# A change to a kernel

A Trainium2 kernel in raw Bass. Each change is traced through the code before it is run; then its result is given, and at the end why.

## The inputs

From the reference program:

~~~python
kernel_name = 'mk_xattn_ffn_d1_seqx_r8_8a40aa'
~~~

The reference program's inputs, by name, type and shape:

~~~text
x: float32 [4, 256, 128]
ctx_768: float32 [4, 256, 96]
L0_xattn_q_w: float32 [128, 128]
L0_xattn_q_b: float32 [128]
L0_xattn_kv_w: float32 [96, 256]
L0_xattn_kv_b: float32 [256]
L0_xattn_proj_w: float32 [128, 128]
L0_xattn_proj_b: float32 [128]
L0_ffn_ln1_w: float32 [128]
L0_ffn_ln2_w: float32 [128]
L0_ffn_Wq: float32 [128, 128]
L0_ffn_bq: float32 [128]
L0_ffn_Wk: float32 [128, 32]
L0_ffn_bk: float32 [32]
L0_ffn_Wv: float32 [128, 32]
L0_ffn_bv: float32 [32]
L0_ffn_qn_w: float32 [8]
L0_ffn_kn_w: float32 [8]
L0_ffn_Wg: float32 [8, 8]
L0_ffn_bg: float32 [8]
L0_ffn_Wo: float32 [128, 128]
L0_ffn_bo: float32 [128]
L0_ffn_Wr: float32 [128, 8]
L0_ffn_br: float32 [8]
L0_ffn_W1: float32 [8, 128, 512]
L0_ffn_b1: float32 [8, 512]
L0_ffn_W2: float32 [8, 256, 128]
L0_ffn_b2: float32 [8, 128]
~~~

## The kernel

This version passes the check below. Parts that the changes do not touch are left out, as marked.

~~~python
import numpy as np
import concourse.bass as bass
from concourse import mybir
from contextlib import ExitStack
B, T, C = 4, 256, 128
CD = 96
H, HD = 16, 8
G = 4
E, HID = 8, 256
P = 128
TT = T // P
NT = B * TT
QKV = C + 2 * G * HD
NPART = 3
ROWS = NPART * NPART * HD
KROWS = 96
RING = 3
PRING = 4
# ... lines 19 to 30 stand in the diff
    ctx = ExitStack()
    with ctx:
        def sb(name, shape, dt=fp32):
            return ctx.enter_context(nc.sbuf_tensor(name, shape, dt))
        def ps(name, cols):
            return ctx.enter_context(nc.psum_tensor(name, [P, cols], fp32))
        def sem(name):
            return ctx.enter_context(nc.semaphore(name))
        X = sb("X", [P, NT, C])
        CT = sb("CT", [CD, B * T])
        COL = sb("COL", [P, NCOL])
        ROW = sb("ROW", [P, NROW])
        WQ, WK, WV = sb("WQ", [C, C]), sb("WK", [CD, C]), sb("WV", [CD, C])
        WP, WQKV = sb("WP", [C, C]), sb("WQKV", [C, QKV])
# ... lines 45 to 51 stand in the diff
        TRIB = sb("TRIB", [P, 4, P], bf16)
        ROPE = sb("ROPE", [P, TT, 2, HD])
        REV = sb("REV", [P, E])
        NEGHALF = sb("NEGHALF", [P, 64])
# ... lines 56 to 66 stand in the diff
        XN = sb("XN", [P, TT, C])
# ... lines 68 to 78 left out
        EX = [sb(f"EX{i}", [P, 4 * T]) for i in range(PRING)]
# ... lines 80 to 96 left out
        QN = sb("QN", [P, TT, NH2 * HD])
# ... lines 98 to 127 stand in the diff
        pool_step = sem("pool_step")
        act_step = sem("act_step")
        scores = sem("scores")
        probs = sem("probs")
        masked = sem("masked")
        pv = sem("pv")
        mx_scores = sem("mx_scores")
        mx_taken = sem("mx_taken")
# ... lines 136 to 153 left out
        o_sb = sem("o_sb")
# ... lines 155 to 175 left out
        xp = sem("xp")
        ss3 = sem("ss3")
        rstd3 = sem("rstd3")
        h2 = sem("h2")
        h2_t = sem("h2_t")
        h2t = sem("h2t")
        lg_ps = sem("lg_ps")
# ... lines 183 to 191 stand in the diff
        def has(i, n=NE):
# ... lines 193 to 195 left out
        BOTH = {"o_sb": 1, "o_t": 2, "on_t": 3}
        def at(step, k, i):
            for table, first, n in ((AT1, 0, B), (AT2, B, B), (BOTH, 0, NE)):
# ... lines 199 to 204 stand in the diff
            if e < B:
                u, q, half = k // 4, k // 2 % 2, k % 2
                return range(4 * u + 2 * half, 4 * u + 2 * half + 2), q, T
# ... lines 208 to 211 left out
        def banks_before(e):
            return sum(nbanks(i) for i in range(e))
# ... lines 214 to 216 left out
        def _(sp):
# ... lines 218 to 228 left out
            def stack(e):
# ... lines 230 to 239 left out
                sp.dma_start(QA[e % RING][0:ROWS, :, :].rearrange("p h t -> p (h t)"),
                             q_rows[e].rearrange("i j (d h) t -> (i j d) (h t)", h=H)).then_inc(stacked[e % RING], 16)
                sp.wait_ge(k_out, 16 * NPART * (e + 1))
                sp.dma_start(KA[e % RING][0:ROWS, 0:nk, :].rearrange("p h t -> p (h t)"),
                             k_e.rearrange("i j (d h) t -> (i j d) (h t)", h=nk)).then_inc(stacked[e % RING], 16)
            for k in range(SLOTS):
                if has(k, B):
# ... lines 247 to 258 stand in the diff
            def link(ins):
                n[0] += 1
                ins.then_inc(pool_step, 1)
                pool.wait_ge(pool_step, n[0])
# ... lines 263 to 293 left out
            pool.wait_ge(ld["tri"], 16)
            for j in range(4):
                pool.tensor_copy(TRIB[:, j, :], TRI[:, :]).then_inc(cst, 1)
            pool.wait_ge(ld["x0"], 16)
            pool.wait_ge(ld["x1"], 16)
# ... lines 299 to 306 stand in the diff
                    pool.wait_ge(hz, b)
# ... lines 308 to 317 stand in the diff
                pool.wait_ge(qkvs, b + 1)
# ... lines 319 to 322 left out
                if b >= RING:
                    pool.wait_ge(pv, BEATS * (B + b - RING + 1))
# ... lines 325 to 329 left out
            def rms3(b):
# ... lines 331 to 333 left out
                rsqrt(SS3[:, 1, :], SS3[:, 0, :], TT, 1.0 / C, 1e-6).then_inc(rstd3, 1)
            def causal(e, i):
                u, kt = i // 2, i % 2
                w = T if kt == 0 else P
                g = BEATS * e + i
                pool.wait_ge(probs, g + 1)
# ... lines 340 to 345 stand in the diff
                        ln1_rstd(k)
                    if B <= k - 2 < NE:
# ... lines 348 to 357 left out
                    if b is not None:
                        ln2_rstd(b)
# ... lines 360 to 368 stand in the diff
            def link(ins):
                n[0] += 1
                ins.then_inc(act_step, 1)
                act.wait_ge(act_step, n[0])
            act.dma_start(ID[:, :], ident).then_inc(ld["id"], 16)
            act.dma_start(WQ[:, :], wq).then_inc(ld["wqk"], 16)
            act.dma_start(ROW[:, :], rows.broadcast_to([P, NROW])).then_inc(ld["rows"], 16)
            act.dma_start(TRI[:, :], tri).then_inc(ld["tri"], 16)
            act.dma_start(WP[:, :], wp).then_inc(ld["wp"], 16)
            act.dma_start(WQKV[:, :], wqkv).then_inc(ld["wqkv"], 16)
            act.dma_start(ROPE[:, :, :, :], rope).then_inc(ld["rope"], 16)
            act.dma_start(WG[:, :], wg).then_inc(ld["wg"], 16)
# ... lines 381 to 387 stand in the diff
                if e:
                    act.wait_ge(q_out, 16 * NPART * e)
                    act.wait_ge(k_out, 16 * NPART * e)
                act.wait_ge(qkf, e + 1)
# ... lines 392 to 397 stand in the diff
                    act.wait_ge(part1, e)
            for k in range(SLOTS):
                for i in range(BEATS):
# ... lines 401 to 413 left out
                    if i == 1 and has(k, B):
# ... lines 415 to 419 left out
                        act.activation(QKF[:, 1, :], MS[:, T:2 * T], ACT.Identity,
                                       bias=COL[:, C_KB:C_KB + 1]).then_inc(qkf, 1)
# ... lines 422 to 429 left out
                    if b is not None:
# ... lines 431 to 433 left out
                        act.activation(QKF[0:G * HD, 1, :], MS[0:G * HD, T:2 * T], ACT.Copy,
                                       scale=COL[0:G * HD, C_KN:C_KN + 1]).then_inc(qkf, 1)
                        split(b + 4)
                    b = at("wo", k, i)
                    if b is not None:
                        act.wait_ge(xp, b + 1)
# ... lines 440 to 452 stand in the diff
                        act.wait_ge(pv, BEATS * (b + 1))
                        if b:
                            act.wait_ge(o_t, b)
                        act.activation(OS[:, :], O[:, :], ACT.Copy).then_inc(o_sb, 1)
                    b = at("on_t", k, i)
                    if b is not None:
# ... lines 459 to 464 left out
                        act.activation(ONT[:, :], MS[:, 0:T], ACT.Copy).then_inc(ont, 1)
                    b = at("gate", k, i)
                    if b is not None:
# ... lines 468 to 473 stand in the diff
                        if k > 1:
                            act.wait_ge(m_rows[(k - 2) % RING], 32 * ring_uses(k - 2))
                        act.activation(MTS[:, :], MSB[0:2 * TT * H, 0:P], ACT.Copy).then_inc(mts, 1)
                        act.wait_ge(mts, k)
                        for part in range(2):
# ... lines 479 to 495 stand in the diff
            def link(ins):
                n[0] += 1
                ins.then_inc(dve_step, 1)
                dve.wait_ge(dve_step, n[0])
# ... lines 500 to 506 left out
            def maxima(e, k):
# ... lines 508 to 512 left out
                dve.tensor_reduce(out=NEGM[:, q, heads[0]:heads[-1] + 1],
                                  in_=MX[g % 2][:, 0:len(heads) * w].rearrange("p (h t) -> p h t", t=w),
                                  axis=AX.X, op=ALU.max, negate=True).then_inc(mx_taken, 1)
            def values(b):
# ... lines 517 to 521 left out
                for s in range(2):
                    for t in range(TT):
                        last = dve.tensor_tensor(
                            VA[b % RING][:, t, :, 8 * s:8 * s + 8]
                            .rearrange("p (r s j) c -> p r s j c", s=2, j=4)[:, :, s, :, :],
                            MS[:, C * t:C * t + C].rearrange("p (r s j c) -> p r s j c", s=2, j=4, c=HD)[:, :, s, :, :],
# ... lines 528 to 533 stand in the diff
                        b = k
# ... lines 535 to 537 left out
                        statistics(X[:, TT * b:TT * b + TT, :], ST, MV1).then_inc(mv1, 1)
# ... lines 539 to 553 left out
                    if b is not None:
# ... lines 555 to 572 left out
                        dve.tensor_reduce(out=SSQ[:, :], in_=SQ[:, :, :].rearrange("p t (c h) -> p t h c", c=HD),
                                          axis=AX.X, op=ALU.add).then_inc(ssq, 1)
# ... lines 575 to 589 left out
                        dve.tensor_tensor(QN[:, :, C:C + G * HD].rearrange("p t (c h) -> p t c h", c=HD),
                                          ROT[:, :, :, H:NH2],
                                          rq_[:, :, None, H:NH2].broadcast_to([P, TT, HD, G]), ALU.mult).then_inc(qn, 1)
                    b = at("wo", k, i)
                    if b is not None:
                        dve.wait_ge(wo_ps, b + 1)
                        dve.wait_ge(z_ready, b + 1)
                        if b:
# ... lines 598 to 612 stand in the diff
                        dve.wait_ge(lg_ps, b + 1)
                        link(dve.tensor_tensor(LG[:, :, :], MS[:, 0:TT * E].rearrange("p (t e) -> p t e", t=TT),
                                               ROW[:, None, R_BR:R_BR + E].broadcast_to([P, TT, E]), ALU.add))
# ... lines 616 to 657 left out
                    if b is not None:
# ... lines 659 to 661 left out
                        dve.scalar_tensor_tensor(GT[:, :], TH[:, :], 1.0, ONT[:, :], ALU.add, ALU.mult)                            .then_inc(gated, 1)
                    if i == 6 and has(k - 1):
                        dve.wait_ge(mx_taken, banks_before(k))
                        if k > 1:
                            dve.wait_ge(m_t, k - 1)
# ... lines 667 to 702 stand in the diff
            def take_misc(reader, count):
# ... lines 704 to 706 left out
            def mm(out_, lhsT, rhs, start=True, stop=True, **kw):
                return nc.tensor.matmul(out_, lhsT, rhs, start=start, stop=stop, **kw)
            def transposes(done, src, w=C):
                for t in range(TT):
                    last = nc.tensor.transpose(MS[:, P * t:P * t + P], src[:, t, :], ID[:, :])
                last.then_inc(done, 1)
# ... lines 713 to 753 left out
            def pv_beat(e, i):
# ... lines 755 to 766 left out
                else:
                    pe.wait_ge(masked, g - BEATS * B + 1)
                w, q0 = (T, 0) if e < B or kt == 0 else (P, P)
                for j in range(4):
                    V_ = VA[e % RING][:, kt, 4 * u + j, :] if e < B else VB[(e - B) % RING][:, kt, u, :]
                    last = mm(O[32 * j:32 * j + 32, T * r + q0:T * r + q0 + w], V_,
# ... lines 773 to 778 stand in the diff
                    steps = ([lambda: score_beat(k - 2, i)] if has(k - 2) else []) \
                        + ([lambda: pv_beat(g // BEATS, g % BEATS)] if 0 <= g < BEATS * NE else [])
# ... lines 781 to 829 left out
                    b = at("wo", k, i)
                    if b is not None:
# ... lines 832 to 838 stand in the diff
                    b = at("h2_t", k, i)
# ... lines 840 to 846 stand in the diff
                            pe.wait_ge(ld["wr"], 16)
# ... lines 848 to 854 stand in the diff
                        take_misc(on, b + 1)
                        pe.wait_ge(o_sb, b + 1)
# ... lines 857 to 879 left out
                    if b is not None:
# ... lines 881 to 884 left out
                        mm(MS[:, 0:T], WG[:, :], ONT[:, :]).then_inc(gate_ps, 1)
                    if i == 6 and has(k - 1):
                        take_misc(mts, k)
                        pe.wait_ge(mhl, k)
                        if k == 1:
# ... lines 890 to 939 stand in the diff
    c, s = np.cos(f).astype(np.float32), np.sin(f).astype(np.float32)
    return np.stack([np.concatenate([c, c], 1), np.concatenate([-s, s], 1)], 1)
def layout(x, ctx_768, L0_xattn_q_w, L0_xattn_q_b, L0_xattn_kv_w, L0_xattn_kv_b, L0_xattn_proj_w,
# ... lines 943 to 955 left out
    cols = np.zeros((P, NCOL), f)
    cols[:, C_QB] = flat(by_column(L0_xattn_q_b))
    cols[:, C_KB] = flat(by_column(L0_xattn_kv_b[:C]))
    cols[:, C_LN1] = L0_ffn_ln1_w
    cols[:, C_LN2] = L0_ffn_ln2_w
# ... lines 961 to 967 stand in the diff
    for h in range(H):
        wg[HD * h:HD * h + HD, HD * h:HD * h + HD] = L0_ffn_Wg
    ii = np.arange(P)
    d = {
# ... lines 972 to 975 left out
        "wp": by_quadrant(L0_xattn_proj_w),
        "wqkv": joint(L0_ffn_Wq, L0_ffn_Wk, L0_ffn_Wv),
# ... lines 978 to 988 stand in the diff
    return {k: np.ascontiguousarray(v) for k, v in d.items()}
def program(nc, shapes):
    aps = [nc.dram_tensor(f"in_{k}", s, d, kind="ExternalInput").ap() for k, s, d in shapes]
    bf16 = mybir.dt.bfloat16
# ... lines 993 to 1000 stand in the diff
    arrays = layout(**{k: np.asarray(v) for k, v in inputs.items()})
# ... lines 1002 to 1005 left out
~~~

## The check

Each version is built for the chip and then run in the instruction-level simulator with its race detector on. The run must end, and the outputs must be finite and agree with the reference within bounds. A version can fail by a data race, a semaphore race, a deadlock, NaN or inf, wrong values, a read of memory that it has not written, or a refusal by the build. The simulator fills memory that was never written with NaN and refuses most reads of bytes that still belong to an earlier tile. The race detector takes semaphore waits and drains, with what follows from them, as order. Queue order serves between TensorE's matmuls and transposes, except in the row-tile case below; on another engine it does not order a compute instruction's write after an earlier compute instruction's read, whatever the distance. It also counts as data races, when nothing orders them, two engines on one PSUM bank and 32-partition quadrant, reads included; two matmuls from different row tiles of one tiling mode into one bank and quadrant; and two Pool instructions in which different Q7 cores both read or both write the same 16 partitions, the cores being counted from each operand's start partition. A wait on an engine's compute instruction covers its earlier compute instructions. Most reads of SBUF or PSUM bytes last written under another tensor's name are refused, padding included.

## Change 1, to the kernel above

~~~diff
--- before.py
+++ after.py
@@ -19,12 +19,20 @@
 UNITS, BEATS = 4, 8
 SCALE = HD ** -0.5
 NEWTON = 3
-C_QB, C_KB, C_LN1, C_LN2, C_QN, C_KN, C_BG, C_B1 = 0, 1, 2, 3, 4, 5, 6, 7
-NCOL = C_B1 + E * 4
+GROUPS = 2
+GT_ = NT // GROUPS
+ET = GT_ + E - 1
+NET = GROUPS * ET
+BIAS = 2 * HID + C
+SKIP = 1 << 20
+C_QB, C_KB, C_LN1, C_LN2, C_QN, C_KN, C_BG, C_P = 0, 1, 2, 3, 4, 5, 6, 7
+NCOL = C_P + 1
+N_I, N_IP, N_BEF = 0, P, 2 * P
+NNUM = N_BEF + E * E
 R_VB, R_PB, R_BQKV, R_BO, R_BR = 0, C, 2 * C, 2 * C + QKV, 3 * C + QKV
 NROW = R_BR + E
-def tuned(nc, x, ctxT, cols, rows, wq, wk, wv, wp, wqkv, wg, wo, wr, w1, w2, b2, ident, tri, rope,
-          revs, ones_row, zero_row, q_rows, k_rows, k2_rows, out):
+def tuned(nc, x, ctxT, cols, rows, wq, wk, wv, wp, wqkv, wg, wo, wr, w1, w2, bias, ident, tri, rope,
+          revs, numbers, ones_row, zero_row, q_rows, k_rows, k2_rows, h_rows, out):
     i32 = mybir.dt.int32
     fp32, bf16 = mybir.dt.float32, mybir.dt.bfloat16
     ALU, ACT, AX = mybir.AluOpType, mybir.ActivationFunctionType, mybir.AxisListType
@@ -45,7 +53,9 @@
         WG, WO, WR = sb("WG", [C, C]), sb("WO", [C, C]), sb("WR", [C, E])
         W1 = sb("W1", [C, E, 2 * HID])
         W2 = sb("W2", [P, E, 2, C])
-        B2 = sb("B2", [E, C])
+        BF = sb("BF", [E, BIAS])
+        BPT = sb("BPT", [E, NPART, BIAS], bf16)
+        BROW = sb("BROW", [KROWS, E * BIAS], bf16)
         ID = sb("ID", [P, P])
         IDB = sb("IDB", [P, P], bf16)
         TRI = sb("TRI", [P, P])
@@ -56,11 +66,14 @@
         QBS = sb("QBS", [P, 1])
         QNS = sb("QNS", [P, 1])
         BGH = sb("BGH", [P, 1])
+        NUM = sb("NUM", [P, NNUM])
+        BEFB = sb("BEFB", [P, P], bf16)
+        ONEB = sb("ONEB", [P, P], bf16)
         XB = sb("XB", [P, NT, C])
         X1 = sb("X1", [P, NT, C])
-        Z = sb("Z", [P, NT, C])
+        Z = sb("Z", [P, TT, C])
         ZB = sb("ZB", [P, NT, C])
-        RR = sb("RR", [P, NT, C])
+        HR = sb("HR", [P, NT, 2, C])
         MV1 = sb("MV1", [P, TT, 2])
         ST = sb("ST", [P, TT, 6])
         SM1 = sb("SM1", [P, 8, TT])
@@ -98,30 +111,49 @@
         TH = sb("TH", [C, T])
         GT = sb("GT", [C, T])
         XP = sb("XP", [P, TT, C])
-        SQX = sb("SQX", [P, TT, C])
         SS3 = sb("SS3", [P, 4, TT])
-        H2 = sb("H2", [P, TT, C])
-        H2T = sb("H2T", [C, B * T])
+        H2T = sb("H2T", [C, T])
         LG = sb("LG", [P, TT, E])
         MXL = sb("MXL", [P, 2, TT])
         EQ = sb("EQ", [P, TT, E])
-        OH = sb("OH", [P, NT, E])
-        OHT = sb("OHT", [E, B * T])
-        SG = [sb(f"SG{i}", [P, 4 * P]) for i in range(2)]
-        AC = [sb(f"AC{i}", [P, 2, 4 * P]) for i in range(2)]
+        OH = sb("OH", [P, NT, E], bf16)
+        CNT = sb("CNT", [P, E])
+        OVER = sb("OVER", [P, E, GT_])
+        TILES = sb("TILES", [P, E])
+        BEFT = sb("BEFT", [P, E, E])
+        FIRST = sb("FIRST", [P, E])
+        AFTER = sb("AFTER", [P, ET, E - 1])
+        EJ = sb("EJ", [P, ET])
+        EJI = [sb(f"EJI{i}", [1, ET], i32) for i in range(GROUPS)]
+        PICK = sb("PICK", [P, 2, GT_, E])
+        RANK = sb("RANK", [P, 2, GT_])
+        PAST = sb("PAST", [P, GT_, GT_ - 1])
+        SLOT = sb("SLOT", [P, 3, GT_])
+        INROW = sb("INROW", [P, GT_, P], bf16)
+        INTILE = sb("INTILE", [P, GT_, 3, ET], bf16)
+        IDS = sb("IDS", [P, 3, ET])
+        IDF = sb("IDF", [P, 2, ET])
+        IDX = [sb(f"IDX{i}", [P, 2, ET], mybir.dt.uint32) for i in range(GROUPS)]
+        GR = sb("GR", [P, ET, 2 * C])
+        HJ = [sb(f"HJ{i}", [C, P]) for i in range(2)]
+        TJ = [sb(f"TJ{i}", [P, HID]) for i in range(2)]
+        AJ = [sb(f"AJ{i}", [P, HID]) for i in range(2)]
+        AT = [sb(f"AT{i}", [P, HID]) for i in range(2)]
         S = [ps(f"S{i}", 1024) for i in range(2)]
         MXX = ps("MXX", 1024)
         MX = [MXX[:, 512 * i:512 * i + 512] for i in range(2)]
         O = ps("O", 512)
         MS = ps("MS", 512)
         MSB = MS[:, :].bitcast(bf16)
-        OHP = O[:, :]
-        U = [S[0], S[1], MXX]
-        Y = [O, MS]
+        U = [S[0][:, 512 * i:512 * i + 512] for i in range(2)]
+        TA = [S[1][:, HID * i:HID * i + HID] for i in range(2)]
+        TRJ = [S[1][:, 512 + P * i:512 + P * i + P] for i in range(2)]
+        Y = [S[1][:, 768 + C * i:768 + C * i + C] for i in range(2)]
         ld = {k: sem(f"ld_{k}") for k in ("x0", "x1", "ctx", "cols", "rows", "id", "wqk", "wv", "wp", "wqkv",
-                                          "tri", "rope", "wg", "wo", "wr", "w1", "w2", "b2", "rev", "pad")}
+                                          "tri", "rope", "wg", "wo", "wr", "w1", "w2", "bias", "rev", "num", "pad")}
         cst = sem("constants_ready")
-        ocst = sem("scaled_wo_ready")
+        route_cst = sem("route_cst")
+        bias_rows = sem("bias_rows")
         xb_ready = sem("xb_ready")
         va_zero = sem("va_zero")
         dve_step = sem("dve_step")
@@ -183,9 +215,23 @@
         oh = sem("oh")
         z_ready = sem("z_ready")
         rr = sem("rr")
-        oh_t, oht = sem("oh_t"), sem("oht")
-        u_ps, sg, ac, y_ps, acc = sem("u_ps"), sem("sg"), sem("ac"), sem("y_ps"), sem("acc")
-        yb_ps, acc0, stored = sem("yb_ps"), sem("acc0"), sem("stored")
+        h_stored = [sem(f"h_stored{b}") for b in range(B)]
+        ranks = sem("ranks")
+        experts_of = sem("experts_of")
+        places = sem("places")
+        ids = sem("ids")
+        idx = sem("idx")
+        gathered = [sem(f"gathered{j}") for j in range(ET)]
+        tr_ps = sem("tr_ps")
+        hj = sem("hj")
+        u_ps = sem("u_ps")
+        tj = sem("tj")
+        aj = sem("aj")
+        ta_ps = sem("ta_ps")
+        at_sb = sem("at_sb")
+        y_ps = sem("y_ps")
+        done = sem("done")
+        scattered = sem("scattered")
         block = ctx.enter_context(nc.Block())
         NE = 2 * B
         SLOTS = NE + 4
@@ -199,6 +245,27 @@
                 if step in table:
                     b, beat = divmod(BEATS * (k - 3 - first) + i - table[step], BEATS)
                     return b if beat == 0 and has(b, n) else None
+        ROUTE = (9 * BEATS + 3, 11 * BEATS + 2)
+        START = (10 * BEATS, 11 * BEATS + 5)
+        GATHER_LAG = 3
+        LAST = SLOTS * BEATS
+        def routing(k, i, lag=0):
+            for g in range(GROUPS):
+                if BEATS * k + i == ROUTE[g] + lag:
+                    return g
+            return None
+        def expert_steps(k, i):
+            now = BEATS * k + i
+            if now < LAST:
+                return [(g, now - START[g]) for g in range(GROUPS) if -1 <= now - START[g] < ET + 3]
+            return [(g, s) for g in range(GROUPS) for s in range(-1, ET + 3) if START[g] + s >= LAST]
+        def rows_of(n, lo, hi):
+            if n < ET:
+                return GR[:, n, lo:hi]
+            j = n - ET
+            return EX[j // 4][:, 2 * C * (j % 4) + lo:2 * C * (j % 4) + hi]
+        def has_tile(j):
+            return 0 <= j < ET
         def nbanks(e):
             return 16 if e < B else 12
         def bank_of(e, k):
@@ -247,12 +314,13 @@
                     stack(k)
                 if B <= k < NE:
                     stack(k)
-            for hf in range(2):
-                sp.wait_ge(acc, (hf + 1) * E)
-                for t in range(4):
-                    n = 4 * hf + t
-                    sp.dma_start(out[n], RR[:, n, :]).then_inc(stored, 16)
-            sp.wait_ge(stored, 16 * NT)
+            for b in range(B):
+                sp.wait_ge(h2, b + 1)
+                sp.wait_ge(rr, b + 1)
+                sp.dma_start(h_rows[T * b:T * b + T].rearrange("(t p) c -> p t c", p=P),
+                             HR[:, TT * b:TT * b + TT, :, :].rearrange("p t a c -> p t (a c)"))\
+                    .then_inc(h_stored[b], 16)
+            sp.wait_ge(scattered, 16 * NET)
         @block.gpsimd
         def _(pool):
             n = [0]
@@ -299,8 +367,18 @@
             pool.wait_ge(ld["rows"], 16)
             pool.tensor_tensor(XB[:, :, :], X[:, :, :],
                                ROW[:, None, R_PB:R_PB + C].broadcast_to([P, NT, C]), ALU.add).then_inc(xb_ready, 1)
-            pool.wait_ge(ld["wo"], 16)
-            pool.tensor_scalar(WO[:, :], WO[:, :], 0.5, None, ALU.mult).then_inc(ocst, 1)
+            pool.tensor_scalar(BEFB[:, :], TRI[:, :], -1.0, 1.0, ALU.mult, ALU.min).then_inc(route_cst, 1)
+            pool.memset(ONEB[:, :], 1.0).then_inc(route_cst, 1)
+            def bias_parts():
+                link(pool.memset(BROW[:, :], 0.0))
+                pool.wait_ge(ld["bias"], 16)
+                link(pool.tensor_scalar(BF[:, 2 * HID:BIAS], BF[:, 2 * HID:BIAS], 2.0, None, ALU.mult))
+                link(pool.tensor_copy(BPT[:, 0, :], BF[:, :]))
+                link(pool.tensor_tensor(BF[:, :], BF[:, :], BPT[:, 0, :], ALU.subtract))
+                link(pool.tensor_copy(BPT[:, 1, :], BF[:, :]))
+                link(pool.tensor_tensor(BPT[:, 2, :], BF[:, :], BPT[:, 1, :], ALU.subtract))
+                for c in range(NPART):
+                    pool.dma_start(BROW[c:c + 1, :], BPT[:, c, :]).then_inc(bias_rows, 16)
             def ln2_rstd(b):
                 pool.wait_ge(mv2, b + 1)
                 if b:
@@ -308,10 +386,12 @@
                 pool.tensor_tensor(SM2[:, 2:4, :], SM2[:, 0:2, :],
                                    NEGHALF[:, 0:2 * TT].rearrange("p (a t) -> p a t", a=2), ALU.pow).then_inc(rstd2, 1)
                 pool.wait_ge(rstd2, b + 1)
+                if b:
+                    pool.wait_ge(z_ready, b)
                 for t in range(TT):
-                    link(pool.tensor_scalar(Z[:, TT * b + t, :], X1[:, TT * b + t, :],
+                    link(pool.tensor_scalar(Z[:, t, :], X1[:, TT * b + t, :],
                                             MV2[:, t, 0:1], SM2[:, 2, t:t + 1], ALU.subtract, ALU.mult))
-                pool.tensor_tensor(ZB[:, TT * b:TT * b + TT, :], Z[:, TT * b:TT * b + TT, :],
+                pool.tensor_tensor(ZB[:, TT * b:TT * b + TT, :], Z[:, :, :],
                                    ROW[:, None, R_BO:R_BO + C].broadcast_to([P, TT, C]), ALU.add)\
                     .then_inc(z_ready, 1)
             def head_squares(b):
@@ -340,6 +420,26 @@
                 v = EX[g % PRING][:, 0:4 * w].rearrange("p (j t) -> p j t", j=4)[:, :, 0:P]
                 pool.affine_select(out=v, in_=v, pattern=[[0, 4], [1, P]], compare_op=ALU.is_ge, fill=0.0,
                                    base=0, channel_multiplier=-1).then_inc(masked, 1)
+            gathered_in_slots = [[] for _ in range(GROUPS)]
+            def gathers_at(g, n0):
+                js = [j for j in range(2 * n0, 2 * n0 + 2) if n0 >= 0 and has_tile(j)]
+                gathered_in_slots[g] += js
+                return js
+            def gather(g, j):
+                if j == 0:
+                    pool.wait_ge(idx, g + 1)
+                    if g:
+                        pool.wait_ge(pv, BEATS * NE)
+                    for b in range(B * g // GROUPS, B * (g + 1) // GROUPS):
+                        pool.wait_ge(h_stored[b], 16)
+                pool.indirect_dma_start(rows_of(ET * g + j, 0, 2 * C), None, h_rows,
+                                        bass.IndirectOffsetOnAxis(IDX[g][:, 0, j:j + 1], 0))\
+                    .then_inc(gathered[j], 16)
+            def scatter(g, j):
+                pool.wait_ge(done, ET * g + j + 1)
+                pool.indirect_dma_start(out, bass.IndirectOffsetOnAxis(IDX[g][:, 1, j:j + 1], 0),
+                                        rows_of(ET * g + j, C, 2 * C), None, bounds_check=B * T - 1, oob_is_err=False)\
+                    .then_inc(scattered, 16)
             for k in range(SLOTS):
                 for i in range(BEATS):
                     if i == 0 and has(k, B) and k:
@@ -360,9 +460,24 @@
                     b = at("wo", k, i)
                     if b is not None:
                         pool.wait_ge(xp, b + 1)
-                        pool.tensor_tensor(RR[:, TT * b:TT * b + TT, :], X1[:, TT * b:TT * b + TT, :],
+                        pool.tensor_tensor(HR[:, TT * b:TT * b + TT, 1, :], X1[:, TT * b:TT * b + TT, :],
                                            XP[:, :, :], ALU.add).then_inc(rr, 1)
                         rms3(b)
+                    if k == 2 and i == 4:
+                        bias_parts()
+                    for g in range(GROUPS):
+                        n0 = BEATS * k + i - ROUTE[g] - GATHER_LAG
+                        for j in gathers_at(g, n0):
+                            gather(g, j)
+                    for g, s in expert_steps(k, i):
+                        if has_tile(s - 3):
+                            scatter(g, s - 3)
+            for j in range(ET):
+                if j not in gathered_in_slots[GROUPS - 1]:
+                    gather(GROUPS - 1, j)
+            for g, s in expert_steps(SLOTS, 0):
+                if has_tile(s - 3):
+                    scatter(g, s - 3)
         @block.scalar
         def _(act):
             n = [0]
@@ -381,7 +496,8 @@
             act.dma_start(WO[:, :], wo).then_inc(ld["wo"], 16)
             act.dma_start(WR[:, :], wr).then_inc(ld["wr"], 16)
             act.dma_start(REV[:, :], revs.broadcast_to([P, E])).then_inc(ld["rev"], 16)
-            act.dma_start(B2[:, :], b2).then_inc(ld["b2"], 16)
+            act.dma_start(BF[:, :], bias).then_inc(ld["bias"], 16)
+            act.dma_start(NUM[:, :], numbers.broadcast_to([P, NNUM])).then_inc(ld["num"], 16)
             act.dma_start(W1[:, :, :], w1).then_inc(ld["w1"], 16)
             act.dma_start(W2[:, :, :, :], w2).then_inc(ld["w2"], 16)
             def split(e):
@@ -392,6 +508,20 @@
                 act.activation(PT[:, 0, :, :], QKF[:, :, :], ACT.Copy).then_inc(part1, 1)
                 act.wait_ge(rest1, e + 1)
                 act.activation(PT[:, 1, :, :], R1[:, :, :], ACT.Copy).then_inc(part2, 1)
+            def expert_step(g, s):
+                if has_tile(s + 1):
+                    n = ET * g + s + 1
+                    act.wait_ge(tr_ps, n + 1)
+                    if n >= 2:
+                        act.wait_ge(u_ps, n - 1)
+                    act.activation(HJ[n % 2][:, :], TRJ[n % 2], ACT.Copy, scale=COL[:, C_LN2:C_LN2 + 1])\
+                        .then_inc(hj, 1)
+                if has_tile(s):
+                    n = ET * g + s
+                    act.wait_ge(u_ps, n + 1)
+                    if n >= 2:
+                        act.wait_ge(aj, n - 1)
+                    act.activation(TJ[n % 2][:, :], U[n % 2][:, HID:2 * HID], ACT.Tanh, scale=0.5).then_inc(tj, 1)
             def qkf_free(e):
                 if e:
                     act.wait_ge(rest1, e)
@@ -440,13 +570,15 @@
                         if b:
                             act.wait_ge(rstd3, b)
                         for t in range(TT):
-                            last = act.activation(SQX[:, t, :], XP[:, t, :], ACT.Square,
+                            last = act.activation(TH[:, P * t:P * t + P], XP[:, t, :], ACT.Square,
                                                   accum_out=SS3[:, 0, t:t + 1])
                         last.then_inc(ss3, 1)
                     b = at("h2_t", k, i)
                     if b is not None:
                         act.wait_ge(h2_t, b + 1)
-                        act.activation(H2T[:, T * b:T * b + T], MS[:, 0:T], ACT.Copy,
+                        if b:
+                            act.wait_ge(lg_ps, b)
+                        act.activation(H2T[:, :], MS[:, 0:T], ACT.Copy,
                                        scale=COL[:, C_LN2:C_LN2 + 1]).then_inc(h2t, 1)
                     b = at("o_sb", k, i)
                     if b is not None:
@@ -468,6 +600,7 @@
                         act.wait_ge(gate_ps, b + 1)
                         if b:
                             act.wait_ge(gated, b)
+                            act.wait_ge(ss3, b)
                         act.activation(TH[:, :], MS[:, 0:T], ACT.Tanh, bias=BGH[:, :], scale=0.5).then_inc(th, 1)
                     if i == 6 and has(k - 1):
                         act.wait_ge(m_t, k)
@@ -479,17 +612,10 @@
                             r = ROWS + part
                             act.dma_start(QA[(k - 1) % RING][r:r + 1, :, :].rearrange("p h (q t) -> p (h q) t", q=TT),
                                           MTS[part * TT * H:(part + 1) * TT * H, :]).then_inc(m_rows[(k - 1) % RING], 16)
-            for hf in range(2):
-                act.wait_ge(oh_t, hf + 1)
-                act.activation(OHT[:, 4 * P * hf:4 * P * hf + 4 * P], OHP[0:E, :], ACT.Copy).then_inc(oht, 1)
-                for e in range(E):
-                    for c in range(2):
-                        m = 2 * (E * hf + e) + c
-                        act.wait_ge(u_ps, m + 1)
-                        if m >= 2:
-                            act.wait_ge(ac, m - 1)
-                        act.activation(SG[m % 2][:, :], U[m % 3][:, 512:1024], ACT.Sigmoid,
-                                       bias=COL[:, C_B1 + 4 * e + 2 + c:C_B1 + 4 * e + 3 + c]).then_inc(sg, 1)
+                    for g, s in expert_steps(k, i):
+                        expert_step(g, s)
+            for g, s in expert_steps(SLOTS, 0):
+                expert_step(g, s)
         @block.vector
         def _(dve):
             n = [0]
@@ -528,6 +654,73 @@
                             ROW[:, R_VB:R_VB + C].rearrange("p (r s j c) -> p r s j c", s=2, j=4, c=HD)[:, :, s, :, :],
                             ALU.add)
                 last.then_inc(va, 1)
+            def total(out_, in_):
+                return dve.tensor_reduce(out=out_, in_=in_, axis=AX.X, op=ALU.add)
+            def route(g):
+                oh_ = OH[:, GT_ * g:GT_ * g + GT_, :]
+                number = NUM[:, N_I:N_I + P]
+                if g == 0:
+                    dve.wait_ge(ld["num"], 16)
+                dve.wait_ge(ranks, g + 1)
+                if g:
+                    dve.wait_ge(ids, g)
+                dve.tensor_tensor(PICK[:, 0, :, :], MX[0][:, 0:GT_ * E].rearrange("p (t e) -> p t e", e=E), oh_,
+                                  ALU.mult)
+                link(dve.tensor_scalar(CNT[:, :], MX[0][:, GT_ * E:GT_ * E + E], 1.0 / P, None, ALU.mult))
+                link(dve.tensor_tensor(OVER[:, :, :], CNT[:, :, None].broadcast_to([P, E, GT_]),
+                                       number[:, None, 0:GT_].broadcast_to([P, E, GT_]), ALU.is_gt))
+                link(total(TILES[:, :], OVER[:, :, :]))
+                link(dve.tensor_tensor(BEFT[:, :, :],
+                                       NUM[:, N_BEF:N_BEF + E * E].rearrange("p (e f) -> p e f", e=E),
+                                       TILES[:, None, :].broadcast_to([P, E, E]), ALU.mult))
+                link(total(FIRST[:, :], BEFT[:, :, :]))
+                dve.tensor_tensor(PICK[:, 1, :, :], oh_, FIRST[:, None, :].broadcast_to([P, GT_, E]), ALU.mult)
+                link(dve.tensor_tensor(AFTER[:, :, :], number[:, 0:ET, None].broadcast_to([P, ET, E - 1]),
+                                       FIRST[:, None, 1:E].broadcast_to([P, ET, E - 1]), ALU.is_ge))
+                total(EJ[:, :], AFTER[:, :, :])
+                link(total(RANK[:, :, :], PICK[:, :, :, :]))
+                dve.tensor_copy(EJI[g][:, :], EJ[0:1, :]).then_inc(experts_of, 1)
+                link(dve.tensor_scalar(SLOT[:, 0, :], RANK[:, 0, :], 1.0 / P, None, ALU.mult))
+                link(dve.tensor_tensor(PAST[:, :, :], SLOT[:, 0, :, None].broadcast_to([P, GT_, GT_ - 1]),
+                                       number[:, None, 1:GT_].broadcast_to([P, GT_, GT_ - 1]), ALU.is_ge))
+                link(total(SLOT[:, 1, :], PAST[:, :, :]))
+                dve.tensor_tensor(SLOT[:, 2, :], SLOT[:, 0, :], SLOT[:, 1, :], ALU.subtract)
+                link(dve.tensor_tensor(RANK[:, 1, :], RANK[:, 1, :], SLOT[:, 1, :], ALU.add))
+                dve.tensor_tensor(INROW[:, :, :], NUM[:, None, N_IP:N_IP + P].broadcast_to([P, GT_, P]),
+                                  SLOT[:, 2, :, None].broadcast_to([P, GT_, P]), ALU.is_equal)
+                link(dve.tensor_tensor(INTILE[:, :, 0, :], number[:, None, 0:ET].broadcast_to([P, GT_, ET]),
+                                       RANK[:, 1, :, None].broadcast_to([P, GT_, ET]), ALU.is_equal))
+                dve.tensor_scalar(INTILE[:, :, 1, :], INTILE[:, :, 0, :], COL[:, C_P:C_P + 1], None, ALU.mult)
+                dve.tensor_tensor(INTILE[:, :, 2, :], INTILE[:, :, 0, :],
+                                  number[:, GT_ * g:GT_ * g + GT_, None].broadcast_to([P, GT_, ET]), ALU.mult)\
+                    .then_inc(places, 1)
+            def indices(g):
+                dve.wait_ge(ids, g + 1)
+                link(dve.tensor_copy(IDS[:, :, :], MX[1][:, 0:3 * ET].rearrange("p (a j) -> p a j", a=3)))
+                link(dve.scalar_tensor_tensor(IDF[:, 0, :], IDS[:, 2, :], float(P), IDS[:, 1, :], ALU.mult, ALU.add))
+                link(dve.scalar_tensor_tensor(IDF[:, 1, :], IDS[:, 0, :], -float(SKIP), IDF[:, 0, :],
+                                              ALU.mult, ALU.add))
+                dve.tensor_copy(IDX[g][:, 0, :], IDF[:, 0, :])
+                dve.tensor_scalar(IDX[g][:, 1, :], IDF[:, 1, :], float(SKIP), None, ALU.add).then_inc(idx, 1)
+            def expert_step(g, s):
+                if has_tile(s):
+                    n = ET * g + s
+                    dve.wait_ge(tj, n + 1)
+                    if n >= 2:
+                        dve.wait_ge(ta_ps, n - 1)
+                    dve.scalar_tensor_tensor(AJ[n % 2][:, :], TJ[n % 2][:, :], 1.0, U[n % 2][:, 0:HID],
+                                             ALU.add, ALU.mult).then_inc(aj, 1)
+                if has_tile(s - 1):
+                    n = ET * g + s - 1
+                    dve.wait_ge(ta_ps, n + 1)
+                    if n >= 2:
+                        dve.wait_ge(y_ps, n - 1)
+                    dve.tensor_copy(AT[n % 2][:, :], TA[n % 2]).then_inc(at_sb, 1)
+                if has_tile(s - 2):
+                    n = ET * g + s - 2
+                    dve.wait_ge(y_ps, n + 1)
+                    dve.scalar_tensor_tensor(rows_of(n, C, 2 * C), Y[n % 2], 0.5, rows_of(n, C, 2 * C),
+                                             ALU.mult, ALU.add).then_inc(done, 1)
             for k in range(SLOTS):
                 for i in range(BEATS):
                     if i == 0 and has(k, B):
@@ -598,15 +791,13 @@
                             dve.wait_ge(h2, b)
                             dve.wait_ge(rr, b)
                             dve.wait_ge(ss3, b)
-                        dve.tensor_tensor(XP[:, :, :], MS[:, 0:T].rearrange("p (t c) -> p t c", t=TT),
-                                          ZB[:, TT * b:TT * b + TT, :], ALU.add).then_inc(xp, 1)
+                        dve.scalar_tensor_tensor(XP[:, :, :], MS[:, 0:T].rearrange("p (t c) -> p t c", t=TT), 0.5,
+                                                 ZB[:, TT * b:TT * b + TT, :], ALU.mult, ALU.add).then_inc(xp, 1)
                     b = at("h2", k, i)
                     if b is not None:
                         dve.wait_ge(rstd3, b + 1)
-                        if b:
-                            dve.wait_ge(h2_t, b)
                         for t in range(TT):
-                            last = dve.tensor_scalar(H2[:, t, :], XP[:, t, :], SS3[:, 1, t:t + 1], None, ALU.mult)
+                            last = dve.tensor_scalar(HR[:, TT * b + t, 0, :], XP[:, t, :], SS3[:, 1, t:t + 1], None, ALU.mult)
                         last.then_inc(h2, 1)
                     b = at("router", k, i)
                     if b is not None:
@@ -667,36 +858,16 @@
                         link(dve.tensor_copy(MHL[:, 0, :, :], NEGM[:, :, :].rearrange("p q h -> p h q")))
                         dve.tensor_tensor(MHL[:, 1, :, :], NEGM[:, :, :].rearrange("p q h -> p h q"), MHL[:, 0, :, :],
                                           ALU.subtract)                            .then_inc(mhl, 1)
-            nacc = 0
-            for hf in range(2):
-                def combine(e):
-                    dve.wait_ge(y_ps, E * hf + e + 1)
-                    for t in range(4):
-                        r = RR[:, 4 * hf + t, :]
-                        last = dve.scalar_tensor_tensor(r, Y[e % 2][:, C * t:C * t + C],
-                                                        OH[:, 4 * hf + t, e:e + 1], r, ALU.mult, ALU.add)
-                    last.then_inc(acc, 1)
-                dve.wait_ge(yb_ps, hf + 1)
-                dve.wait_ge(rr, B)
-                dve.tensor_tensor(RR[:, 4 * hf:4 * hf + 4, :], RR[:, 4 * hf:4 * hf + 4, :],
-                                  Y[1][:, :].rearrange("p (t c) -> p t c", t=4), ALU.add).then_inc(acc0, 1)
-                for e in range(E):
-                    for c in range(2):
-                        m = 2 * (E * hf + e) + c
-                        dve.wait_ge(sg, m + 1)
-                        if e >= 2 or hf:
-                            dve.wait_ge(y_ps, E * hf + e - 1)
-                        dve.scalar_tensor_tensor(AC[e % 2][:, c, :], U[m % 3][:, 0:512],
-                                                 COL[:, C_B1 + 4 * e + c:C_B1 + 4 * e + 1 + c], SG[m % 2][:, :],
-                                                 ALU.add, ALU.mult).then_inc(ac, 1)
-                    if e == 0:
-                        dve.wait_ge(acc0, hf + 1)
-                    if e:
-                        if e > 1:
-                            dve.wait_ge(acc, E * hf + e - 1)
-                        combine(e - 1)
-                dve.wait_ge(acc, E * hf + E - 1)
-                combine(E - 1)
+                    g = routing(k, i)
+                    if g is not None:
+                        route(g)
+                    g = routing(k, i, 2)
+                    if g is not None:
+                        indices(g)
+                    for g, s in expert_steps(k, i):
+                        expert_step(g, s)
+            for g, s in expert_steps(SLOTS, 0):
+                expert_step(g, s)
         @block.tensor
         def _(pe):
             last_reader = [None]
@@ -773,6 +944,83 @@
                               EX[g % PRING][:, w * j:w * j + w], start=s == 0 and kt == 0, stop=s == 1 and kt == 1,
                               tile_position=(0, 32 * j), skip_group_check=True)
                 last.then_inc(pv, 1)
+            def rank_tokens(g):
+                if g == 0:
+                    pe.wait_ge(route_cst, 2)
+                    pe.wait_ge(mx_taken, banks_before(NE))
+                else:
+                    pe.wait_ge(places, g)
+                pe.wait_ge(oh, B * (g + 1) // GROUPS)
+                rank = MX[0][:, 0:GT_ * E].rearrange("p (t e) -> p t e", e=E)
+                mm(rank, BEFB[:, :], OH[:, GT_ * g:GT_ * g + GT_, :], stop=False, skip_group_check=True)
+                for t in range(GT_):
+                    oh_ = OH[:, GT_ * g + t:GT_ * g + t + 1, :]
+                    if t < GT_ - 1:
+                        later = GT_ - 1 - t
+                        mm(rank[:, t + 1:GT_, :], ONEB[:, :], oh_.broadcast_to([P, later, E]), start=False,
+                           skip_group_check=True)
+                    last = mm(MX[0][:, GT_ * E:GT_ * E + E], ONEB[:, :], oh_[:, 0, :], start=False,
+                              skip_group_check=True)
+                last.then_inc(ranks, 1)
+            def name_slots(g):
+                pe.wait_ge(places, g + 1)
+                if g:
+                    pe.wait_ge(idx, g)
+                for t in range(GT_):
+                    last = mm(MX[1][:, 0:3 * ET], INROW[:, t, :], INTILE[:, t, :, :].rearrange("p a j -> p (a j)"),
+                              start=t == 0, stop=t == GT_ - 1)
+                last.then_inc(ids, 1)
+            expert = {}
+            def load_expert(g, j):
+                if j == 0:
+                    pe.wait_ge(experts_of, g + 1)
+                expert[ET * g + j] = pe.value_load(EJI[g][0:1, j:j + 1], min_val=0, max_val=E - 1)
+            W1F = W1[:, :, :].rearrange("p e f -> p (e f)")
+            W2F = W2[:, :, :, :].rearrange("p e k c -> p (e k c)")
+            def expert_step(g, s):
+                if s == -1:
+                    load_expert(g, 0)
+                    load_expert(g, 1)
+                    if g == 0:
+                        pe.wait_ge(ld["w1"], 16)
+                        pe.wait_ge(ld["w2"], 16)
+                        pe.wait_ge(bias_rows, 16 * NPART)
+                        pe.wait_ge(probs, BEATS * NE)
+                if has_tile(s + 2) and s >= 0:
+                    load_expert(g, s + 2)
+                if has_tile(s + 1):
+                    n = ET * g + s + 1
+                    pe.wait_ge(gathered[s + 1], 16 * (g + 1))
+                    if n >= 2:
+                        pe.wait_ge(hj, n - 1)
+                    nc.tensor.transpose(TRJ[n % 2], rows_of(n, 0, C), ID[:, :]).then_inc(tr_ps, 1)
+                if has_tile(s):
+                    n = ET * g + s
+                    pe.wait_ge(hj, n + 1)
+                    if n >= 2:
+                        pe.wait_ge(aj, n - 1)
+                    mm(U[n % 2], ONEB[0:KROWS, :], BROW[:, bass.ds(expert[n] * BIAS, 2 * HID)], stop=False)
+                    mm(U[n % 2], HJ[n % 2][:, :], W1F[:, bass.ds(expert[n] * (2 * HID), 2 * HID)], start=False)\
+                        .then_inc(u_ps, 1)
+                if has_tile(s - 1):
+                    n = ET * g + s - 1
+                    pe.wait_ge(aj, n + 1)
+                    if n >= 2:
+                        pe.wait_ge(at_sb, n - 1)
+                    for c in range(2):
+                        last = nc.tensor.transpose(TA[n % 2][:, P * c:P * c + P], AJ[n % 2][:, P * c:P * c + P],
+                                                   ID[:, :])
+                    last.then_inc(ta_ps, 1)
+                if has_tile(s - 2):
+                    n = ET * g + s - 2
+                    pe.wait_ge(at_sb, n + 1)
+                    if n >= 2:
+                        pe.wait_ge(done, n - 1)
+                    mm(Y[n % 2], ONEB[0:KROWS, :], BROW[:, bass.ds(expert[n] * BIAS + 2 * HID, C)], stop=False)
+                    for c in range(2):
+                        last = mm(Y[n % 2], AT[n % 2][:, P * c:P * c + P],
+                                  W2F[:, bass.ds(expert[n] * (2 * C) + C * c, C)], start=False, stop=c == 1)
+                    last.then_inc(y_ps, 1)
             for k in range(SLOTS):
                 for i in range(BEATS):
                     g = BEATS * (k - 2) + i - 2
@@ -832,7 +1080,7 @@
                         take_misc(xp, b + 1)
                         pe.wait_ge(gated, b + 1)
                         if b == 0:
-                            pe.wait_ge(ocst, 1)
+                            pe.wait_ge(ld["wo"], 16)
                         for t in range(TT):
                             last = mm(MS[:, C * t:C * t + C], GT[:, P * t:P * t + P], WO[:, :])
                         last.then_inc(wo_ps, 1)
@@ -840,7 +1088,7 @@
                     if b is not None:
                         take_misc(h2t, b + 1)
                         pe.wait_ge(h2, b + 1)
-                        transposes(h2_t, H2)
+                        transposes(h2_t, HR[:, TT * b:TT * b + TT, 0, :])
                     b = at("router", k, i)
                     if b is not None:
                         if b == 0:
@@ -848,7 +1096,7 @@
                         take_misc(oh, b + 1)
                         pe.wait_ge(h2t, b + 1)
                         for t in range(TT):
-                            last = mm(MS[:, E * t:E * t + E], H2T[:, T * b + P * t:T * b + P * t + P], WR[:, :])
+                            last = mm(MS[:, E * t:E * t + E], H2T[:, P * t:P * t + P], WR[:, :])
                         last.then_inc(lg_ps, 1)
                     b = at("o_t", k, i)
                     if b is not None:
@@ -890,50 +1138,18 @@
                             pe.wait_ge(cst, 4)
                         nc.tensor.transpose(MSB[0:2 * TT * H, 0:P], MHL[:, :, :, :].rearrange("p a h t -> p (a h t)"),
                                             IDB[:, :]).then_inc(m_t, 1)
-            pe.wait_ge(oh, B)
-            pe.wait_ge(ld["w1"], 16)
-            pe.wait_ge(ld["w2"], 16)
-            pe.wait_ge(ld["b2"], 16)
-            def outer(hf, e):
-                pe.wait_ge(ac, 2 * (E * hf + e) + 2)
-                yn = E * hf + e
-                if e >= 2:
-                    pe.wait_ge(acc, yn - 1)
-                elif hf:
-                    pe.wait_ge(acc, E * hf)
-                    pe.wait_ge(acc0, hf + 1)
-                elif e == 1:
-                    pe.wait_ge(acc0, 1)
-                for t in range(4):
-                    for c in range(2):
-                        last = mm(Y[e % 2][:, C * t:C * t + C], AC[e % 2][:, c, P * t:P * t + P], W2[:, e, c, :],
-                                  start=c == 0, stop=c == 1)
-                last.then_inc(y_ps, 1)
-            for hf in range(2):
-                if hf:
-                    pe.wait_ge(acc, E * hf)
-                for t in range(4):
-                    last = nc.tensor.transpose(OHP[0:E, P * t:P * t + P], OH[:, 4 * hf + t, :], ID[:, :])
-                last.then_inc(oh_t, 1)
-                pe.wait_ge(oht, hf + 1)
-                for t in range(4):
-                    last = mm(Y[1][:, C * t:C * t + C], OHT[:, 4 * P * hf + P * t:4 * P * hf + P * t + P], B2[:, :])
-                last.then_inc(yb_ps, 1)
-                for e in range(E):
-                    for c in range(2):
-                        m = 2 * (E * hf + e) + c
-                        if m >= 3:
-                            pe.wait_ge(ac, m - 2)
-                        for half in range(2):
-                            f = HID * half + P * c
-                            last = mm(U[m % 3][:, 512 * half:512 * half + 512], W1[:, e, f:f + P],
-                                      H2T[:, 512 * hf:512 * hf + 512])
-                        last.then_inc(u_ps, 1)
-                    if e:
-                        outer(hf, e - 1)
-                outer(hf, E - 1)
-_INS = ("x", "ctxT", "cols", "rows", "wq", "wk", "wv", "wp", "wqkv", "wg", "wo", "wr", "w1", "w2", "b2",
-        "ident", "tri", "rope", "revs", "ones_row", "zero_row")
+                    g = routing(k, i)
+                    if g is not None:
+                        rank_tokens(g)
+                    g = routing(k, i, 1)
+                    if g is not None:
+                        name_slots(g)
+                    for g, s in expert_steps(k, i):
+                        expert_step(g, s)
+            for g, s in expert_steps(SLOTS, 0):
+                expert_step(g, s)
+_INS = ("x", "ctxT", "cols", "rows", "wq", "wk", "wv", "wp", "wqkv", "wg", "wo", "wr", "w1", "w2", "bias",
+        "ident", "tri", "rope", "revs", "numbers", "ones_row", "zero_row")
 def rope_table():
     inv = (1.0 / 10000.0 ** (np.arange(0, HD, 2, dtype=np.float32) / HD)).astype(np.float32)
     f = np.arange(T, dtype=np.float32)[:, None] * inv[None, :]
@@ -961,7 +1177,7 @@
     cols[:, C_QN] = np.repeat(L0_ffn_qn_w, H)
     cols[:G * HD, C_KN] = np.repeat(L0_ffn_kn_w, G)
     cols[:, C_BG] = np.tile(L0_ffn_bg, H)
-    cols[:, C_B1:] = np.asarray(L0_ffn_b1).reshape(E * 4, P).T
+    cols[:, C_P] = np.arange(P)
     rows = np.concatenate([L0_xattn_kv_b[C:], L0_xattn_proj_b, joint(L0_ffn_bq, L0_ffn_bk, L0_ffn_bv), L0_ffn_bo,
                            L0_ffn_br])[None, :].astype(f)
     wg = np.zeros((C, C), f)
@@ -978,11 +1194,12 @@
         "wg": wg, "wo": by_quadrant(L0_ffn_Wo), "wr": L0_ffn_Wr,
         "w1": np.asarray(L0_ffn_W1).transpose(1, 0, 2),
         "w2": np.asarray(L0_ffn_W2).reshape(E, 2, P, C).transpose(2, 0, 1, 3),
-        "b2": L0_ffn_b2,
+        "bias": np.concatenate([L0_ffn_b1, L0_ffn_b2], 1),
         "ident": np.eye(P, dtype=f),
         "tri": np.where(ii[None, :] > ii[:, None], -1e30, 0.0).astype(f),
         "rope": rope_table().reshape(TT, P, 2, HD).transpose(1, 0, 2, 3),
         "revs": np.arange(E, 0, -1, dtype=f)[None, :],
+        "numbers": np.concatenate([ii, ii / P, (ii[None, :E] < ii[:E, None]).ravel()]).astype(f)[None, :],
         "ones_row": np.full((1, H * T // 2), 0x3F803F80, np.uint32).view(f),
         "zero_row": np.zeros((1, H * T // 2), f),
     }
@@ -993,8 +1210,9 @@
     q_rows = nc.dram_tensor("q_rows", [2 * B, NPART, NPART, H * HD, T], bf16, kind="Internal").ap()
     k_rows = nc.dram_tensor("k_rows", [B, NPART, NPART, H * HD, T], bf16, kind="Internal").ap()
     k2_rows = nc.dram_tensor("k2_rows", [B, NPART, NPART, G * HD, T], bf16, kind="Internal").ap()
-    out = nc.dram_tensor("out_0", [NT, P, C], mybir.dt.float32, kind="ExternalOutput").ap()
-    tuned(nc, *aps, q_rows, k_rows, k2_rows, out)
+    h_rows = nc.dram_tensor("h_rows", [B * T, 2 * C], mybir.dt.float32, kind="Internal").ap()
+    out = nc.dram_tensor("out_0", [B * T, C], mybir.dt.float32, kind="ExternalOutput").ap()
+    tuned(nc, *aps, q_rows, k_rows, k2_rows, h_rows, out)
 def kernel(**inputs):
     import concourse.bacc as bacc
     from concourse.bass_utils import run_bass_kernel_spmd
~~~

### Trace

1. Hunks, in order.
- Constants: GT_=4, ET=4+8-1=11, NET=22, BIAS=2*256+128=640, SKIP, new COL and NUM columns.
- SBUF: B2, RR, SQX, H2, OHT, SG and AC leave; BF, BPT, BROW, NUM, HR, GR, HJ, TJ, AJ, AT and the routing buffers arrive. Z shrinks to TT, H2T to T.
- PSUM: U, TA, TRJ and Y are views of S[0] and S[1].
- Semaphores: h_stored, ranks, places, ids, idx, gathered, tr_ps, hj, u_ps, tj, aj, ta_ps, at_sb, y_ps, done, scattered.
- Schedule: ROUTE=(75,90), START=(80,93), LAST=96.
- SP stores HR to h_rows. Pool makes BEFB, ONEB and BROW, gathers and scatters.
- ACT, DVE and PE get expert_step; DVE gets route and indices, PE rank_tokens and name_slots.
- Host: bias, numbers, h_rows and a flat out.

2. Removed `ocst`. WO was halved by Pool; now `pe.wait_ge(ld["wo"], 16)` orders the load, and the 0.5 moves into `scalar_tensor_tensor(XP..., 0.5, ZB, mult, add)`. That reads MS, one PSUM operand. It closes.

3. Z with one batch's space. Does Pool's rewrite for batch b race with ZB's read in b-1? `if b: pool.wait_ge(z_ready, b)` covers the Pool instruction that read Z. H2T is likewise reused behind `act.wait_ge(lg_ps, b)`. TH doubles as scratch for the squares: the tanh waits `ss3` b, and the squares of b follow `xp`, which follows wo_ps, whose matmul waited `gated`. Both close.

4. The removed wait `dve.wait_ge(h2_t, b)` protected one shared H2. HR has separate rows per batch, `TT * b + t`, so no earlier read exists to protect.

5. Bias rows. The memset of BROW is linked before the parts, and each BPT write is linked before its DMA. Three DMAs raise bias_rows to 48; PE waits 16*3=48. Rows 3 to 95 are zero, so ONEB[0:96] against BROW sums the three parts. The W2 half is doubled because Y is later multiplied by 0.5. Values agree.

6. Ranking. TRI is -1e30 above the diagonal; times -1, min 1, gives 1 there and a zero elsewhere. The first matmul writes columns 0:32 of MX[0] with start; the counts go to columns 32:40 with start=False, where the bits were just cleared, so t=0 overwrites and t=1..3 add. Bank MX[0] is free after `mx_taken`, and for g=1 after `places`; the DVE reads of it precede the places instruction. MX[1] waits `idx`, after the IDS copy. These are one bank each with one reader, so they close.

7. Tile count and indices. At most 11 tiles arise from 512 tokens in 8 experts. An unused slot gets IDF[1]=0, then SKIP added, 1048576, above the bound 1023 with oob_is_err=False. Gather index 0 is legal there. The second group's rows lie in EX: j//4 ≤ 2, four rows of 256 columns in 1024. Size fits, and the gather waits the last pv.

8. Semaphore reuse: can gather(1,j) satisfy the wait at 16 for group 0? It needs idx 2, hence ids 2, hence PE's beat 91; PE waited on gathered[10] at s=9, beat 89. Ordered.

9. Queues across the groups: beat 92 PE has (0,12) and (1,-1) and waits gathered[0]≥32. Pool issues that at beat 93 after scatter(0,9), whose `done` follows Y(9) from beat 91. No cycle is seen in the printed lines.

10. PSUM geometry. S[1] is 1024 fp32, 4 KiB, two banks. TA[0] and TA[1] are columns 0:256 and 256:512, both in the first bank. TRJ is 512:768 and Y 768:1024, all four views in the second bank. U[0] and U[1] are a bank each. Is each shared bank kept to one engine at a time?

11. U first: ACT reads columns 256:512, raising tj; DVE's aj waits `tj, n+1`; PE's rewrite waits `aj, n-1`. With a bank per parity this is ordered.

12. TA, step s=2 in group 0. PE transposes tile 1 into TA[1] after `pe.wait_ge(aj, n + 1)`, aj ≥ 2; for n=1 the `at_sb` wait is skipped. DVE issued at s=1: aj for tile 1 (raising aj to 2), then `tensor_copy(AT[0], TA[0])`. So the increment that frees PE comes before the copy on DVE. PE's other waits, hj ≥ 3 and aj for older tiles, do not include that copy, because ACT's hj waits only tr_ps and u_ps.

13. Middle trip, s=6: PE writes TA for tile 5 after aj ≥ 6 and at_sb ≥ 4, the latter covering tiles 0 to 3. DVE's copy of tile 4 follows aj for tile 5 on its queue and raises at_sb to 5, which PE has not awaited. Both touch the same bank on all 128 partitions. The Trainium skill's PSUM page says a different address in one bank and quadrant still collides, and asks for guarding by bank rather than by address. Nothing orders these.

14. The second bank has the same trouble. At step s ACT reads TRJ of tile s+1; PE meanwhile may write Y of tile s-2 after only aj of s-1 and at_sb of s-2, neither of which implies hj of s+1. Also, Y(n) waits `done, n-1`, so DVE's read of Y(n-1) in that bank is open. ACT reading TRJ and DVE reading Y are likewise unordered.

15. Does queue order help? It serves only between TensorE instructions; these pairs are PE against DVE, PE against ACT and ACT against DVE. The parity waits protect addresses, not banks.

16. Ranking: the routing and data movement trace as consistent. The bank sharing in S[1] is certain on every schedule as an unordered pair, already by group 0's early steps. Builder acceptance of the register offsets and the BROW DMA shapes cannot be settled from the printed lines. The forecast is a data race by PSUM bank conflict, first on TA or the TRJ/Y bank.

Verdict before the run: it fails with a data race (chance of passing: 8 in 100).

### Result

The version failed with a data race.

~~~text
PsumBankConflict: PSUM bank conflict (core 0): PE WRITE(S1) and the earlier Activation READ(S1) both use PSUM bank 3, partitions 0-31, and nothing orders them: the earlier instruction is Activation instruction #169 and engine PE is only synchronized with Activation instructions through #168.
Prior Instruction I-1035 : ACT Activation wait:S[tr_ps]>=1 out=[dt.float32@HJ0_set:[[128, 128], [1, 128]]] in=[dt.float32@S1_set+512:[[1024, 128], [1, 128]], 0, dt.float32@COL_set+3:[[8, 128], [1, 1]], 0] func=ActivationFunctionType.Copy  update:S[hj]++1
Current Instruction I-3464 :  PE Matmult wait:S[gathered1]>=16 out=[dt.float32@S1_set+640:[[1024, 128], [1, 128]]] in=[dt.float32@ID_set:[[128, 128], [1, 128]], dt.float32@GR_set+256:[[2816, 128], [1, 128]]] start_tensor_calc=True stop_tensor_calc=True is_transpose=True tile_size=(128, 128) tile_position=(0, 0)  update:S[tr_ps]++1
~~~

## Trying a fix

Step 14 found this fault: waits by parity in the bank shared by TRJ and Y. In the message, ACT #169 reads TRJ[0] at S1+512 while PE writes TRJ[1] at S1+640, both in bank 3; `hj` is not awaited when n is 1. Steps 12 and 13 name TA's bank.

~~~diff
--- before.py
+++ after.py
@@ -992,6 +992,8 @@
                     n = ET * g + s + 1
                     pe.wait_ge(gathered[s + 1], 16 * (g + 1))
-                    if n >= 2:
-                        pe.wait_ge(hj, n - 1)
+                    if n:
+                        pe.wait_ge(hj, n)
+                    if g or s > 2:
+                        pe.wait_ge(done, ET * g + max(0, s - 2))
                     nc.tensor.transpose(TRJ[n % 2], rows_of(n, 0, C), ID[:, :]).then_inc(tr_ps, 1)
                 if has_tile(s):
@@ -1006,6 +1008,6 @@
                     n = ET * g + s - 1
                     pe.wait_ge(aj, n + 1)
-                    if n >= 2:
-                        pe.wait_ge(at_sb, n - 1)
+                    if n:
+                        pe.wait_ge(at_sb, n)
                     for c in range(2):
                         last = nc.tensor.transpose(TA[n % 2][:, P * c:P * c + P], AJ[n % 2][:, P * c:P * c + P],
@@ -1015,6 +1017,7 @@
                     n = ET * g + s - 2
                     pe.wait_ge(at_sb, n + 1)
-                    if n >= 2:
-                        pe.wait_ge(done, n - 1)
+                    if n:
+                        pe.wait_ge(done, n)
+                    pe.wait_ge(hj, min(n + 4, ET * (g + 1)))
                     mm(Y[n % 2], ONEB[0:KROWS, :], BROW[:, bass.ds(expert[n] * BIAS + 2 * HID, C)], stop=False)
                     for c in range(2):
~~~

PE now writes TRJ, TA or Y only after every earlier read of that bank. At step s, TRJ needs `done` s-2 and Y needs `hj` s+2, capped at 11 per group; at the handover TRJ of tile 11 needs `done` 11, from Y already issued. Each count comes from the previous step, or from ACT's HJ in the same step, so no cycle appears. Left-out lines and later routing or scatter faults remain the risk. Chance of passing: 77 in 100.

The patched version passed the check.

The run confirms the simulator check only; the patched version was not run on a chip. The patch cures the fault: parity slices remain, each bank with one user at a time, giving up overlap of PE writes with reads of the other slice. Y in `O`, behind `o_sb`, is an alternative. The forecast's "Each count comes from the previous step" misses `done` 11 at the handover: DVE raises it in beat 92, which PE is in. "Step 14 found this fault" holds for the bank and its parity waits, not for the reported pair, ACT's read of one TRJ slice against PE's write of the other. No hunk ran alone.

## Why change 1 failed

The deciding rule is in the Trainium skill's PSUM page and the check: two engines on one bank and 32-partition quadrant need an order, reads included, whatever the address. Before the change the experts' tail kept TensorE's outputs in whole banks, `U = [S[0], S[1], MXX]` and `Y = [O, MS]`, behind waits on their readers. A chip is at risk too: the page reports error 1004 and mostly wrong data for the reader when such accesses overlap in time.

The trace in hindsight. Steps 10, 12 and 15 decided it. The pair reported first is never named: step 14 pairs ACT's TRJ read with PE's Y write, and step 16 offers "first on TA or the TRJ/Y bank", whose second half fits. The TA pair of step 12 and the Y pairs of step 14 recount as open, but no run reported them, since the message stops earlier; the patched version orders them with its full waits. The result settles step 16's doubt: the build accepted the register offsets and DMA shapes.

To carry over. When parity double buffers are cut as column slices of one PSUM tensor, work out each slice's 2 KiB bank; where slices share a bank and a 32-partition quadrant, accesses by two engines to any of them, reads included, need an order from a wait or from what follows from waits, and the first trips, where `if n >= 2` skips the wait, should be tested.
